# A change to a kernel

A Trainium2 kernel in Tile for eight cores. Each change is traced through the code before it is run; then its result is given, and at the end why.

## The inputs

From the reference program:

~~~python
kernel_name = 'mk_seq_preln_d1_jaxref_r8_7dae99'
_drawn_inputs = setup_float32
def setup_float32(seed: int=0):
    np.random.seed(seed)
    _w = jnp.asarray
    def _L0_attn_setup():
        import jax, jax.numpy as jnp
        import numpy as np
        import math
        DIM_EMB = 128
        DIM_QK = 128
        DIM_V = 128
        NORM_FACT = 1.0 / math.sqrt(DIM_EMB)
        key = jax.random.key(0)
        k0, k1, k2, k3 = jax.random.split(key, 4)
        x = jax.random.normal(k0, (4, 512, DIM_EMB), dtype=jnp.float32)
        s = 1.0 / math.sqrt(DIM_EMB)
        Wq = jax.random.uniform(k1, (DIM_QK, DIM_EMB), jnp.float32, -s, s)
        Wk = jax.random.uniform(k2, (DIM_QK, DIM_EMB), jnp.float32, -s, s)
        Wv = jax.random.uniform(k3, (DIM_V, DIM_EMB), jnp.float32, -s, s)
        return {'x': x, 'Wq': Wq, 'Wk': Wk, 'Wv': Wv}
    _L0_attn_in = _L0_attn_setup()
    def _L0_ffn_setup():
        import jax, jax.numpy as jnp
        import numpy as np
        B, S, D, E = (4, 256, 128, 8)
        H = 2 * D
        key = jax.random.key(0)
        ks = jax.random.split(key, 7)
        s_d = 1.0 / np.sqrt(D)
        s_h = 1.0 / np.sqrt(H)
        return {'x': jax.random.normal(ks[0], (B, S, D), dtype=jnp.float32), 'w_router': jax.random.normal(ks[1], (D, E), dtype=jnp.float32) * s_d, 'b_router': jnp.zeros((E,), dtype=jnp.float32), 'w1': jax.random.normal(ks[2], (E, D, H), dtype=jnp.float32) * s_d, 'b1': jnp.zeros((E, H), dtype=jnp.float32), 'w2': jax.random.normal(ks[3], (E, H, D), dtype=jnp.float32) * s_h, 'b2': jnp.zeros((E, D), dtype=jnp.float32)}
    _L0_ffn_in = _L0_ffn_setup()
    _d = {'L0_attn_x': _L0_attn_in['x'], 'L0_attn_Wq': _L0_attn_in['Wq'], 'L0_attn_Wk': _L0_attn_in['Wk'], 'L0_attn_Wv': _L0_attn_in['Wv'], 'L0_ffn_w_router': _L0_ffn_in['w_router'], 'L0_ffn_b_router': _L0_ffn_in['b_router'], 'L0_ffn_w1': _L0_ffn_in['w1'], 'L0_ffn_b1': _L0_ffn_in['b1'], 'L0_ffn_w2': _L0_ffn_in['w2'], 'L0_ffn_b2': _L0_ffn_in['b2']}
    _x0 = _d['L0_attn_x']
    _d['L0_attn_x'] = jax.random.normal(jax.random.fold_in(jax.random.key(0), 1), (4, 1024, 128), dtype=_x0.dtype)
    del _x0
    return _d
def setup_float32(seed=0):
    import zlib
    import numpy as np
    out = dict(_drawn_inputs(seed))
    spreads = {'L0_ffn_b_router': (0.0, 0.1), 'L0_ffn_b1': (0.0, 0.305), 'L0_ffn_b2': (0.0, 0.1)}
    factors = {}
    for name, (base, spread) in spreads.items():
        noise = np.random.default_rng([zlib.crc32(name.encode()), seed]).standard_normal(out[name].shape)
        drawn = base * np.exp(spread * noise) if base else spread * noise
        out[name] = jnp.asarray(drawn.astype(out[name].dtype))
    for name, factor in factors.items():
        out[name] = (out[name] * factor).astype(out[name].dtype)
    return out
def setup_inputs():
    return {k: jnp.asarray(v).astype(jnp.bfloat16) for k, v in setup_float32(0).items()}
~~~

## The kernel

This version passes the check below.

~~~python
import math
import concourse.bass as bass
from concourse import mybir
from concourse.kernels.custom_comms.operand import get_peer_info
from concourse.libnrt import PhysicalAddress, logical_to_physical_core_id
BF = mybir.dt.bfloat16
F32 = mybir.dt.float32
ACTF = mybir.ActivationFunctionType
ALU = mybir.AluOpType
AX = mybir.AxisListType
EPS = 1e-5
BIG = 1e30
I32 = mybir.dt.int32
PM = (5, 0)
NP = max(PM)
LO = min(PM)
GATED = {(0, 5), (1, 3), (1, 4), (1, 5)}
G0, G1 = 3, 6
ENG = (mybir.EngineType.PE, mybir.EngineType.Activation, mybir.EngineType.DVE)
ORDERED = {*ENG, mybir.EngineType.Pool}
NORM2 = 43.0
ON_POOL = {(0, 7), (1, 6), (1, 7)}
SPLIT = set()
R128 = math.sqrt(128.0)
def input_shard_spec():
    return {"L0_attn_x": (("core_a", "core_b"), None, None)}
def kernel(tc, ins, outs):
    nc = tc.nc
    out = outs[0]
    x = ins["L0_attn_x"]
    with (
        tc.sbuf_pool(name="const", bufs=1) as cp,
        tc.sbuf_pool(name="work", bufs=1) as wp,
        tc.psum_pool(name="ps", bufs=1) as pp,
    ):
        def acc(name, dt=F32):
            return pp.tile([128, 512 if dt == F32 else 1024], dt, name=name, tag="acc", bufs=8)
        x_sb = wp.tile([128, 8, 128], BF, name="x_sb")
        xv = x[0].rearrange("(h g p j) d -> h p g (j d)", h=2, g=2, p=128, j=2)
        for h in range(2):
            nc.sync.dma_start(
                out=x_sb[:, 4 * h : 4 * h + 4, :].rearrange("p (g j) d -> p g (j d)", g=2), in_=xv[h])
        nc.scalar.preload_act_table_set("natural_log_exp_and_others")
        wq = cp.tile([128, 128], BF, name="wq")
        wk = cp.tile([128, 128], BF, name="wk")
        wv = cp.tile([128, 128], BF, name="wv")
        nc.scalar.dma_start(out=wq[:], in_=ins["L0_attn_Wq"][:, :])
        nc.scalar.dma_start(out=wk[:], in_=ins["L0_attn_Wk"][:, :])
        nc.scalar.dma_start(out=wv[:], in_=ins["L0_attn_Wv"][:, :])
        b1n = cp.tile([8, 256], BF, name="b1n")
        nc.sync.dma_start(out=b1n[:], in_=ins["L0_ffn_b1"][:, :])
        w1 = cp.tile([128, 8, 256], BF, name="w1")
        w2 = cp.tile([128, 8, 2, 128], BF, name="w2")
        wr = cp.tile([128, 8], BF, name="wr")
        nc.sync.dma_start(out=w2[:], in_=ins["L0_ffn_w2"].rearrange("e (p c) d -> p e c d", c=2))
        nc.sync.dma_start(out=w1[:], in_=ins["L0_ffn_w1"].rearrange("e d h -> d e h"))
        nc.sync.dma_start(out=wr[:], in_=ins["L0_ffn_w_router"][:, :])
        zz = cp.tile([128, 512], BF, name="zz")
        nc.vector.memset(zz[:], 0.0)
        ones = cp.tile([128, 128], BF, name="ones")
        nc.vector.memset(ones[:], 1.0)
        epsc = cp.tile([128, 1], F32, name="epsc")
        nc.gpsimd.memset(epsc[:], EPS)
        ident = cp.tile([128, 128], BF, name="ident")
        nc.gpsimd.memset(ident[:], 0.0)
        nc.gpsimd.affine_select(
            out=ident[:], in_=ident[:], compare_op=ALU.not_equal, fill=1.0, base=0,
            pattern=[[-1, 128]], channel_multiplier=1,
        )
        def warm(n, name):
            d_ps = acc(name)
            for _ in range(n):
                nc.tensor.matmul(d_ps[:, 0:512], lhsT=zz[:, 0:128], rhs=zz[:], start=True, stop=True)
        every = [wp.tile([128, 7, 256], BF, name=f"every{g}") for g in range(2)]
        nc.gpsimd.memset(every[0][:], 0.0)
        nc.gpsimd.memset(every[1][:, 0:6, :], 0.0)
        b2p = cp.tile([128, 128], BF, name="b2p")
        nc.vector.memset(b2p[:].bitcast(F32), 0.0)
        nc.sync.dma_start(out=b2p[0:8, :], in_=ins["L0_ffn_b2"][:, :])
        brp = cp.tile([128, 8], BF, name="brp")
        nc.vector.memset(brp[:], 0.0)
        nc.sync.dma_start(out=brp[0:1, :], in_=ins["L0_ffn_b_router"][:].unsqueeze(0))
        xown = wp.tile([128, 4, 128], BF, name="xown")
        rev = cp.tile([128, 2, 8], F32, name="rev")
        pv = cp.tile([128, 1], F32, name="pv")
        eye = cp.tile([8, 8], F32, name="eye")
        neg = cp.tile([8, 8], F32, name="neg")
        pen = cp.tile([128, NP, 2, 128], BF, name="pen")
        b1t = cp.tile([128, 2, 8], F32, name="b1t")
        nb1 = cp.tile([128, 2, 8], F32, name="nb1")
        tab = [cp.tile([128, 128], BF, name=f"tab{q}") for q in range(2)]
        tf = [cp.tile([40, 128], F32, name=f"tf{q}") for q in range(2)]
        sel = cp.tile([128, 40], BF, name="sel")
        noth = cp.tile([128, 8, 8], BF, name="noth")
        rb1 = cp.tile([128, 8, 2], BF, name="rb1")
        radj = cp.tile([128, 8 - LO, 2, 40], BF, name="radj")
        for z in (sel, radj, pen, *tab):
            zf = z[:].bitcast(F32)
            nc.vector.memset(zf, 0.0)
        def constants():
            nc.gpsimd.iota(rev[:], pattern=[[0, 2], [-1, 8]], base=8, channel_multiplier=0,
                           allow_small_or_imprecise_dtypes=True)
            nc.gpsimd.memset(pv[:], -1.0)
            for r0 in (0, 32):
                nc.gpsimd.iota(pv[r0 : r0 + 8, :], pattern=[[0, 1]], base=8, channel_multiplier=-1,
                               allow_small_or_imprecise_dtypes=True)
            for r0 in (0, 32):
                nc.gpsimd.tensor_copy(sel[0:8, r0 : r0 + 8], ident[0:8, 0:8])
            nc.gpsimd.memset(noth[:], -1.0)
            nc.gpsimd.affine_select(out=noth[:], in_=noth[:], compare_op=ALU.not_equal, fill=0.0, base=0,
                                    pattern=[[1, 8], [-1, 8]], channel_multiplier=0)
            nc.gpsimd.memset(noth[:, G0:G1, :], 0.0)
            nc.gpsimd.affine_select(out=noth[:, G0:G1, :], in_=noth[:, G0:G1, :], compare_op=ALU.not_equal, fill=1.0,
                                    base=G0, pattern=[[1, G1 - G0], [-1, 8]], channel_multiplier=0)
        def bias_columns():
            b1_ps = acc("b1_ps", BF)
            for c in range(2):
                nc.tensor.transpose(
                    b1_ps[:, c * 8 : c * 8 + 8],
                    b1n[:].rearrange("e (p c) -> e c p", c=2)[:, c, :],
                    ident[0:8, 0:8],
                )
            return b1_ps
        def bias_rest(b1_ps):
            nc.vector.tensor_copy(b1t[:], b1_ps[:, 0:16].rearrange("p (c e) -> p c e", c=2))
            nc.gpsimd.tensor_scalar(out=rb1[:].rearrange("p e c -> p c e"), in0=b1t[:], scalar1=0.0, scalar2=None,
                                    op0=ALU.max)
            nc.gpsimd.tensor_copy(rb1[:, G0:G1, :].rearrange("p e c -> p c e"), b1t[:, :, G0:G1])
            nc.gpsimd.tensor_scalar(out=nb1[:], in0=b1t[:], scalar1=-1.0, scalar2=None, op0=ALU.mult)
            for r0 in (0, 32):
                nc.gpsimd.tensor_tensor(
                    out=radj[:, :, :, r0 : r0 + 8],
                    in0=rb1[:, LO:8, :].unsqueeze(3).to_broadcast([128, 8 - LO, 2, 8]),
                    in1=noth[:, LO:8, :].unsqueeze(2).to_broadcast([128, 8 - LO, 2, 8]), op=ALU.mult)
            nc.gpsimd.tensor_copy(eye[:], ident[0:8, 0:8])
            nc.gpsimd.tensor_scalar(out=neg[:], in0=eye[:], scalar1=-1.0, scalar2=BIG, op0=ALU.add, op1=ALU.mult)
            penalties(range(0, NP))
        def penalties(es):
            for e in es:
                nc.gpsimd.tensor_scalar(
                    out=pen[0:8, e, :, :], in0=b1n[:].rearrange("e (p c) -> e c p", c=2),
                    scalar1=eye[:, e : e + 1], scalar2=neg[:, e : e + 1], op0=ALU.mult, op1=ALU.add)
        tps = {}
        def bias_table(q, es):
            first = q not in tps
            if first:
                tps[q] = acc(f"t_ps{q}")
            if q == 0 and first:
                nc.tensor.matmul(tps[q][0:40, 0:128], lhsT=sel[:], rhs=b2p[:], start=True, stop=False)
            last = 7 if q == 0 else PM[0] - 1
            for e in es:
                for c in range(2):
                    nc.tensor.matmul(tps[q][0:40, 0:128], lhsT=radj[:, e - LO, c, :], rhs=w2[:, e, c, :],
                                     start=(q == 1 and first and e == es[0] and c == 0),
                                     stop=(e == last and c == 1))
            return tps[q]
        def copy_table(q, t_ps):
            nc.scalar.copy(tf[q][:], t_ps[0:40, 0:128])
        def split_table(q):
            if q == 1:
                nc.gpsimd.tensor_tensor(out=tf[1][:], in0=tf[1][:], in1=tf[0][:], op=ALU.add)
            nc.gpsimd.tensor_copy(tab[q][0:40, :], tf[q][:])
            nc.gpsimd.tensor_tensor(out=tab[q][32:40, :], in0=tf[q][32:40, :], in1=tab[q][32:40, :], op=ALU.subtract)
        st = wp.tile([128, 8, 3], F32, name="st")
        rs = wp.tile([128, 8], F32, name="rs")
        rl = wp.tile([128, 8], F32, name="rl")
        nm = wp.tile([128, 8], F32, name="nm")
        xh = wp.tile([128, 8, 128], BF, name="xh")
        xt = wp.tile([128, 1024], BF, name="xt")
        a_sb = cp.tile([128, 128], BF, name="a_sb")
        wvt = cp.tile([128, 128], BF, name="wvt")
        gt = wp.tile([128, 512], BF, name="gt")
        def xhat(j, eng):
            if eng is nc.scalar:
                nc.scalar.activation(xh[:, j, :], x_sb[:, j, :], ACTF.Identity,
                                     bias=nm[:, j : j + 1], scale=rs[:, j : j + 1])
            else:
                eng.tensor_scalar(
                    out=xh[:, j, :], in0=x_sb[:, j, :], scalar1=st[:, j, 1:2],
                    scalar2=rs[:, j : j + 1], op0=ALU.subtract, op1=ALU.mult)
        def neg_mean(h):
            hs = slice(4 * h, 4 * h + 4)
            nc.vector.scalar_tensor_tensor(out=nm[:, hs], in0=st[:, hs, 1], scalar=-1.0, in1=rs[:, hs],
                                           op0=ALU.mult, op1=ALU.mult)
        def front():
            half_pe = nc.tensor.partition_id() % 2
            half_g = nc.gpsimd.partition_id() % 2
            warm(6, "warm0")
            for h in range(2):
                hs = slice(4 * h, 4 * h + 4)
                for g in range(2 * h, 2 * h + 2):
                    nc.vector.bn_stats(
                        out=st[:, 2 * g : 2 * g + 2, :].rearrange("p t s -> p (t s)"),
                        in_=x_sb[:, 2 * g : 2 * g + 2, :].rearrange("p t d -> p d t"),
                    )
                nc.scalar.activation(rl[:, hs], st[:, hs, 2], ACTF.Ln, bias=epsc[:], scale=1.0 / 128.0)
                nc.scalar.activation(rs[:, hs], rl[:, hs], ACTF.Exp, scale=-0.5)
            neg_mean(0)
            for j in range(3):
                xhat(j, nc.vector)
            neg_mean(1)
            for j, eng in ((7, nc.gpsimd), (3, nc.scalar), (4, nc.vector), (5, nc.vector), (6, nc.scalar)):
                xhat(j, eng)
            nc.gpsimd.tensor_copy(xown[:], x_sb[:, bass.ds(half_g * 4, 4), :])
            nc.gpsimd.memset(every[1][:, 6, :], 0.0)
            constants()
            a_ps = acc("a_ps")
            nc.tensor.matmul(a_ps[:, 0:128], lhsT=wq[:], rhs=wk[:], start=True, stop=True)
            nc.scalar.copy(a_sb[:], a_ps[:, 0:128])
            xt_ps = [acc(f"xt_ps{h}", BF) for h in range(2)]
            for j in range(8):
                nc.tensor.transpose(xt_ps[j // 4][:, (j % 4) * 128 : (j % 4 + 1) * 128], xh[:, j, :], ident[:])
            wvt_ps = acc("wvt_ps", BF)
            nc.tensor.transpose(wvt_ps[:, 0:128], wv[:], ident[:])
            nc.vector.tensor_copy(xt[:, 0:512], xt_ps[0][:, 0:512])
            nc.vector.tensor_copy(xt[:, 512:1024], xt_ps[1][:, 0:512])
            b1_ps = bias_columns()
            warm(2, "warm1")
            for q, cpy in ((0, nc.scalar.copy), (1, nc.vector.tensor_copy)):
                g_ps = acc(f"g_ps{q}")
                nc.tensor.matmul(g_ps[:, 0:256], lhsT=a_sb[:], rhs=xt[:, bass.ds(half_pe * 512 + q * 256, 256)],
                                 start=True, stop=True)
                cpy(gt[:, 256 * q : 256 * q + 256], g_ps[:, 0:256])
            nc.vector.tensor_scalar(out=wvt[:], in0=wvt_ps[:, 0:128], scalar1=1.0 / R128, scalar2=None, op0=ALU.mult)
            warm(1, "warm2")
            bias_rest(b1_ps)
        va = wp.tile([128, 8, 129], BF, name="va")
        nc.gpsimd.memset(va[:, :, 128:129], 1.0)
        def values(h):
            v_ps = acc(f"v_ps{h}")
            for j in range(4):
                k = 4 * h + j
                nc.tensor.matmul(v_ps[:, j * 128 : (j + 1) * 128], lhsT=xt[:, k * 128 : (k + 1) * 128],
                                 rhs=wvt[:], start=True, stop=True)
            nc.vector.tensor_copy(va[:, 4 * h : 4 * h + 4, 0:128],
                                  v_ps[:].rearrange("p (a b) -> p a b", a=4))
        h1 = wp.tile([128, 4, 128], F32, name="h1")
        rc = wp.tile([128, 4], F32, name="rc")
        st2 = wp.tile([128, 4, 3], F32, name="st2")
        rs2 = wp.tile([128, 4], F32, name="rs2")
        rl2 = wp.tile([128, 4], F32, name="rl2")
        x2 = wp.tile([128, 4, 128], BF, name="x2")
        x2t = wp.tile([128, 512], BF, name="x2t")
        pt = wp.tile([128, 2, 8, 256], BF, name="pt")
        lmx = wp.tile([128, 4], F32, name="lmx")
        dl = wp.tile([128, 4, 8], F32, name="dl")
        sl = wp.tile([128, 4, 8], F32, name="sl")
        ixc = wp.tile([128, 4], BF, name="ixc")
        ex = wp.tile([128, 4, 8], F32, name="ex")
        pr = wp.tile([128, 4], F32, name="pr")
        prs = wp.tile([128, 4], F32, name="prs")
        oht = wp.tile([128, 512], BF, name="oht")
        ixp = {}
        x2m = wp.tile([128, 2, 8, 256], BF, name="x2m")
        hm = wp.tile([128, 2, 8, 2, 256], BF, name="hm")
        fin = [wp.tile([128, 256], BF, name=f"fin{g}") for g in range(2)]
        dg = wp.tile([128, 4, 128], BF, name="dg")
        mx = wp.tile([128, 4, 2], F32, name="mx")
        def true_max():
            for t in range(4):
                for kk in range(2):
                    l_ps = acc(f"l_ps{t}{kk}")
                    nc.tensor.matmul(l_ps[:], lhsT=gt[:, t * 128 : (t + 1) * 128],
                                     rhs=xt[:, kk * 512 : kk * 512 + 512], start=True, stop=True)
                    nc.vector.tensor_reduce(out=mx[:, t, kk : kk + 1], in_=l_ps[:], axis=AX.X, op=ALU.max)
                nc.vector.tensor_tensor(out=mx[:, t, 0:1], in0=mx[:, t, 0:1], in1=mx[:, t, 1:2], op=ALU.max)
                nc.vector.tensor_scalar(out=dg[:, t, :], in0=ident[:], scalar1=mx[:, t, 0:1], scalar2=-1.0,
                                        op0=ALU.mult, op1=ALU.mult)
        def logits(q, kk):
            lt_ps = acc(f"lt_ps{q}{kk}")
            for k2 in range(2):
                k = kk * 2 + k2
                nc.tensor.matmul(lt_ps[:, k2 * 256 : (k2 + 1) * 256], lhsT=xt[:, k * 128 : (k + 1) * 128],
                                 rhs=gt[:, q * 256 : (q + 1) * 256], start=True, stop=True)
            nc.scalar.activation(pt[:, q, 2 * kk : 2 * kk + 2, :].rearrange("p a b -> p (a b)"), lt_ps[:], ACTF.Exp)
        def shifted_logits(k):
            lt_ps = acc(f"ls_ps{k}")
            nc.tensor.matmul(lt_ps[:], lhsT=ones[:], rhs=dg[:].rearrange("p a b -> p (a b)"), start=True, stop=False)
            nc.tensor.matmul(lt_ps[:], lhsT=xt[:, k * 128 : (k + 1) * 128], rhs=gt[:], start=False, stop=True)
            nc.scalar.activation(pt[:, :, k, :], lt_ps[:].rearrange("p (q n) -> p q n", q=2), ACTF.Exp)
        ops = {}
        def slot(d, key, name, again):
            if not again:
                d[key] = acc(name)
            return d[key]
        def mix(t, again, ks=range(8)):
            q, i = t // 2, t % 2
            if ks[0] == 0:
                slot(ops, t, f"o_ps{t}", again and t > 1)
            for k in ks:
                nc.tensor.matmul(ops[t][:, 0:129], lhsT=pt[:, q, k, i * 128 : (i + 1) * 128], rhs=va[:, k, :],
                                 start=(k == 0), stop=(k == 7))
        def inverse(t):
            nc.vector.reciprocal(rc[:, t : t + 1], ops[t][:, 128:129])
        def residual(t):
            nc.vector.scalar_tensor_tensor(
                out=h1[:, t, :], in0=ops[t][:, 0:128], scalar=rc[:, t : t + 1], in1=xown[:, t, :],
                op0=ALU.mult, op1=ALU.add)
        hs = wp.tile([128, 4, 128], F32, name="hs")
        def residual_split(t):
            nc.scalar.activation(hs[:, t, :], ops[t][:, 0:128], ACTF.Copy, scale=rc[:, t : t + 1])
            nc.gpsimd.tensor_tensor(out=h1[:, t, :], in0=hs[:, t, :], in1=xown[:, t, :], op=ALU.add)
        def stats2(q):
            qs = slice(2 * q, 2 * q + 2)
            nc.vector.bn_stats(
                out=st2[:, qs, :].rearrange("p t s -> p (t s)"),
                in_=h1[:, qs, :].rearrange("p t d -> p d t"),
            )
        def xhat2(q):
            x2t_ps = acc(f"x2t_ps{q}", BF)
            for t in range(2 * q, 2 * q + 2):
                nc.vector.tensor_scalar(
                    out=x2[:, t, :], in0=h1[:, t, :], scalar1=st2[:, t, 1:2],
                    scalar2=rs2[:, t : t + 1], op0=ALU.subtract, op1=ALU.mult)
                nc.tensor.transpose(x2t_ps[:, (t - 2 * q) * 128 : (t - 2 * q + 1) * 128], x2[:, t, :], ident[:])
            return x2t_ps
        def evac2(q, x2t_ps):
            nc.vector.tensor_copy(x2t[:, 256 * q : 256 * q + 256], x2t_ps[:, 0:256])
        rps = {}
        def scores(q):
            r_ps = slot(rps, q, f"r_ps{q}", False)
            for t in range(2):
                rr = r_ps[:, t * 8 : t * 8 + 8]
                nc.tensor.matmul(rr, lhsT=x2t[:, q * 256 + t * 128 : q * 256 + (t + 1) * 128], rhs=wr[:],
                                 start=True, stop=False)
                nc.tensor.matmul(rr, lhsT=ones[:], rhs=brp[:], start=False, stop=True)
        def router(q):
            qs = slice(2 * q, 2 * q + 2)
            r_ps = rps[q]
            lg = r_ps[:, 0:16].rearrange("p (a b) -> p a b", a=2)
            nc.vector.tensor_reduce(out=lmx[:, qs], in_=lg, axis=AX.X, op=ALU.max)
            for t in range(2):
                nc.vector.scalar_tensor_tensor(out=sl[:, 2 * q + t, :], in0=lg[:, t, :],
                                               scalar=lmx[:, 2 * q + t : 2 * q + t + 1], in1=rev[:, 0, :],
                                               op0=ALU.is_ge, op1=ALU.mult)
            nc.vector.tensor_reduce(out=ixc[:, qs], in_=sl[:, qs, :], axis=AX.X, op=ALU.max)
            nc.vector.tensor_tensor(out=dl[:, qs, :], in0=lg, in1=lmx[:, qs].unsqueeze(2).to_broadcast([128, 2, 8]),
                                    op=ALU.subtract)
        ixs = wp.tile([128, 2, 256], BF, name="ixs")
        def copy_index(q):
            (nc.vector.tensor_copy if q else nc.scalar.copy)(ixs[:, q, :], ixp[q][:, 0:256])
        def index(q, again=False):
            ixp[q] = acc(f"ix_ps{q}", BF)
            for t in range(2):
                nc.tensor.transpose(ixp[q][:, t * 128 : (t + 1) * 128],
                                    ixc[:, 2 * q + t : 2 * q + t + 1].to_broadcast([128, 128]), ident[:])
        def onehot(q):
            nc.vector.tensor_scalar(out=oht[:, q * 256 : q * 256 + 256], in0=ixs[:, q, :] if q else ixp[q][:, 0:256], scalar1=pv[:],
                                    scalar2=None, op0=ALU.is_equal)
        def exps(q):
            qs = slice(2 * q, 2 * q + 2)
            nc.scalar.activation(ex[:, qs, :], dl[:, qs, :], ACTF.Exp)
        def prob(q):
            qs = slice(2 * q, 2 * q + 2)
            nc.vector.tensor_reduce(out=prs[:, qs], in_=ex[:, qs, :], axis=AX.X, op=ALU.add)
            nc.vector.reciprocal(pr[:, qs], prs[:, qs])
        w1v = w1[:].rearrange("p e (h c) -> p e c h", c=2)
        def gate(q, e):
            nc.vector.tensor_scalar(out=x2m[:, q, e, :], in0=ixs[:, q, :] if q else ixp[q][:, 0:256],
                                    scalar1=float(8 - e), scalar2=None, op0=ALU.is_equal)
        def masked(q, e):
            if (q, e) in ON_POOL:
                m = x2m[:, q, e, :]
                nc.gpsimd.tensor_scalar(out=m, in0=ixs[:, q, :], scalar1=float(8 - e), scalar2=None, op0=ALU.is_equal)
                nc.gpsimd.tensor_tensor(out=m, in0=m, in1=x2t[:, 256 * q : 256 * q + 256], op=ALU.mult)
                return
            nc.vector.scalar_tensor_tensor(
                out=x2m[:, q, e, :], in0=ixs[:, q, :], scalar=float(8 - e),
                in1=x2t[:, 256 * q : 256 * q + 256], op0=ALU.is_equal, op1=ALU.mult)
        def layer1(q, e):
            for c in range(2):
                if c == 0 or (q, e) in SPLIT:
                    hps[q, e, c] = acc(f"h_ps{q}{e}{c}")
                else:
                    hps[q, e, c] = hps[q, e, 0]
                rhs = x2t[:, 256 * q : 256 * q + 256] if (q, e) in GATED else x2m[:, q, e, :]
                nc.tensor.matmul(hps[q, e, c][:, c * 256 : c * 256 + 256], lhsT=w1v[:, e, c, :], rhs=rhs,
                                 start=True, stop=True)
        def relu1(q, e, cs=range(2)):
            for c in cs:
                hc = hps[q, e, c][:, c * 256 : c * 256 + 256]
                if (q, e) in GATED:
                    nc.vector.scalar_tensor_tensor(out=hm[:, q, e, c, :], in0=hc, scalar=nb1[:, c, e : e + 1],
                                                   in1=x2m[:, q, e, :], op0=ALU.max, op1=ALU.mult)
                elif c == 1 and (q, e) in SPLIT:
                    nc.vector.tensor_scalar(out=hm[:, q, e, c, :], in0=hc, scalar1=b1t[:, c, e : e + 1], scalar2=0.0,
                                            op0=ALU.add, op1=ALU.max)
                else:
                    nc.scalar.activation(hm[:, q, e, c, :], hc, ACTF.Relu, bias=b1t[:, c, e : e + 1])
        hps = {}
        def open1(q, e, again=False):
            hp = slot(hps, (q, e), f"h_ps{q}{e}", again)
            for c in range(2):
                nc.tensor.matmul(hp[:, c * 256 : c * 256 + 256], lhsT=w1v[:, e, c, :],
                                 rhs=x2t[:, 256 * q : 256 * q + 256], start=(c == 0), stop=False)
        def close1(q, e):
            hp = hps[q, e]
            for c in range(2):
                nc.tensor.matmul(hp[:, c * 256 : c * 256 + 256], lhsT=pen[:, e, c, :],
                                 rhs=oht[:, 256 * q : 256 * q + 256], start=False, stop=(c == 1))
            ho = hm[:, q, e, :, :].rearrange("p c n -> p (c n)")
            nc.scalar.activation(ho, hp[:], ACTF.Relu)
        yp = {}
        def layer2(q, e, last=False, ts=None):
            for t in range(2) if ts is None else ts:
                first = (q, t) not in yp
                if first:
                    yp[q, t] = acc(f"y_ps{q}{t}") if q or not t else yp[q, 0]
                yt = yp[q, t][:, t * 128 : t * 128 + 128]
                own = q == 1
                for c in range(2):
                    nc.tensor.matmul(yt, lhsT=hm[:, q, e, c, t * 128 : (t + 1) * 128], rhs=w2[:, e, c, :],
                                     start=(first and c == 0 and (own or t == 0)),
                                     stop=(last and c == 1 and (own or t == 1)))
        def lookup(q):
            for t in range(2):
                nc.tensor.matmul(yp[q, t][:, t * 128 : t * 128 + 128],
                                 lhsT=oht[:, q * 256 + t * 128 : q * 256 + (t + 1) * 128], rhs=tab[q][:],
                                 start=False, stop=False)
        def finish(q):
            for t in range(2):
                nc.vector.scalar_tensor_tensor(
                    out=fin[q][:, t * 128 : t * 128 + 128], in0=yp[q, t][:, t * 128 : t * 128 + 128],
                    scalar=pr[:, 2 * q + t : 2 * q + t + 1], in1=h1[:, 2 * q + t, :], op0=ALU.mult, op1=ALU.add)
        sq = wp.tile([128, 512], BF, name="sq")
        inr = wp.tile([128, 4], BF, name="inr")
        flag = wp.tile([128, 1], I32, name="flag")
        def squares():
            nc.vector.tensor_tensor(out=sq[:], in0=gt[:], in1=gt[:], op=ALU.mult)
        def norms():
            n_ps = acc("n_ps")
            for t in range(4):
                nc.tensor.matmul(n_ps[:, t : t + 1], lhsT=sq[:, t * 128 : (t + 1) * 128], rhs=ones[:, 0:1],
                                 start=True, stop=True)
            nc.vector.tensor_scalar(out=inr[:], in0=n_ps[:, 0:4], scalar1=NORM2, scalar2=None, op0=ALU.is_le)
        def verdict():
            c_ps = acc("c_ps")
            nc.tensor.matmul(c_ps[:, 0:4], lhsT=ones[:], rhs=inr[:], start=True, stop=True)
            with nc.allow_low_precision("integers up to 512"):
                nc.vector.tensor_reduce(out=flag[:], in_=c_ps[:, 0:4], axis=AX.X, op=ALU.add)
        def stats2_act(q):
            qs = slice(2 * q, 2 * q + 2)
            nc.scalar.activation(rl2[:, qs], st2[:, qs, 2], ACTF.Ln, bias=epsc[:], scale=1.0 / 128.0)
            nc.scalar.activation(rs2[:, qs], rl2[:, qs], ACTF.Exp, scale=-0.5)
        def attend(again):
            if again:
                true_max()
                for k in range(8):
                    shifted_logits(k)
            else:
                front()
                squares()
                logits(0, 0)
                logits(0, 1)
                values(0)
                logits(0, 2)
                norms()
                values(1)
                logits(0, 3)
                logits(1, 0)
                logits(1, 1)
                verdict()
                mix(0, again, range(4))
                mix(1, again, range(4))
            for t in range(2):
                mix(t, again, range(0 if again else 4, 8))
            for t in range(2):
                inverse(t)
            for t in range(2):
                residual(t)
            if not again:
                logits(1, 2)
                logits(1, 3)
                t_ps = bias_table(0, range(PM[0], 8))
            stats2(0)
            for k in range(0, 8, 2):
                mix(2, again, range(k, k + 2))
                mix(3, again, range(k, k + 2))
            if not again:
                nc.vector.tensor_copy(tf[0][:], t_ps[0:40, 0:128])
            good = None if again else nc.values_load(flag[0:1, 0:1], engines=ENG, min_val=0, max_val=512)
            stats2_act(0)
            return good
        def experts():
            bias_table(1, range(0, 2))
            xa = xhat2(0)
            inverse(2)
            inverse(3)
            residual_split(2)
            residual_split(3)
            split_table(0)
            bias_table(1, range(2, 4))
            evac2(0, xa)
            scores(0)
            for e in range(4):
                open1(0, e)
            router(0)
            index(0)
            open1(0, 4)
            tp = bias_table(1, range(4, 5))
            layer1(0, 5)
            stats2(1)
            onehot(0)
            gate(0, 5)
            stats2_act(1)
            copy_index(0)
            copy_table(1, tp)
            masked(0, 7)
            split_table(1)
            exps(0)
            close1(0, 0)
            close1(0, 1)
            xa = xhat2(1)
            close1(0, 2)
            relu1(0, 5, (0,))
            evac2(1, xa)
            masked(0, 6)
            relu1(0, 5, (1,))
            close1(0, 3)
            scores(1)
            layer2(0, 0)
            close1(0, 4)
            layer1(0, 6)
            router(1)
            prob(0)
            layer2(0, 1)
            layer1(1, 3)
            index(1)
            copy_index(1)
            relu1(0, 6)
            layer1(0, 7)
            relu1(0, 7)
            masked(1, 0)
            masked(1, 6)
            masked(1, 7)
            exps(1)
            gate(1, 3)
            masked(1, 1)
            relu1(1, 3)
            layer2(0, 5)
            layer2(0, 2)
            layer1(1, 0)
            relu1(1, 0)
            lookup(0)
            layer2(0, 3)
            layer1(1, 4)
            layer2(0, 4)
            layer1(1, 1)
            relu1(1, 1)
            gate(1, 4)
            masked(1, 2)
            relu1(1, 4)
            layer2(0, 6)
            layer1(1, 5)
            gate(1, 5)
            layer2(0, 7, True)
            finish(0)
            relu1(1, 5)
            layer1(1, 2)
            relu1(1, 2)
            layer2(1, 3)
            layer1(1, 6)
            relu1(1, 6)
            onehot(1)
            layer2(1, 0)
            layer1(1, 7)
            layer2(1, 4)
            prob(1)
            relu1(1, 7)
            layer2(1, 1)
            lookup(1)
            layer2(1, 5)
            layer2(1, 2)
            for t in range(2):
                for e in (6, 7):
                    layer2(1, e, e == 7, (t,))
            finish(1)
        with tc.manual_schedule(engines=ORDERED):
            good = attend(False)
            with tc.If(good < 512):
                attend(True)
            experts()
        ov = out.rearrange("b s d -> (b s d)").rearrange("(r g p f) -> g p r f", r=8, g=2, p=128)
        with tc.collective(replica_groups=[list(range(8))], shared_outs=[e[:] for e in every], sems=2) as cc:
            for arm in tc.SwitchCoreId([mybir.EngineType.Pool], n=128):
                rank = arm.logical % 8
                base = arm.logical - rank
                pas = [PhysicalAddress.from_phys(logical_to_physical_core_id(base + r, arm.node_id_4),
                                                 node_id=arm.node_id_4) for r in range(8)]
                for g in range(2):
                    if rank:
                        peer = get_peer_info(pas[rank], pas[0])
                        cc.remote_dma(every[g][:, rank - 1, :], fin[g][:], remote_sem=cc.sems[g],
                                      pid=peer.peer_pid, routing_id=peer.peer_routing_id, dma_engine_mask=peer.peer_dma_mask)
                    else:
                        if g == 0:
                            cc.wait_entry_barrier(synchronizes=[e[:] for e in every])
                        inc = sum(bin(get_peer_info(pas[r], pas[0]).peer_dma_mask).count("1")
                                  for r in range(1, 8))
                        cc.wait_inc(cc.sems[g], inc, acquire=[every[g][:]])
        with tc.manual_schedule(engines={mybir.EngineType.SP}):
            nc.sync.dma_start(out=ov[0][:, 0, :], in_=fin[0][:])
            nc.sync.dma_start(out=ov[0][:, 1:8, :], in_=every[0][:])
            nc.sync.dma_start(out=ov[1][:, 0, :], in_=fin[1][:])
            nc.sync.dma_start(out=ov[1][:, 1:8, :], in_=every[1][:])
~~~

## The check

Each version is built for the chip and then run in the instruction-level simulator with its race detector on. The run must end, and the outputs must be finite and agree with the reference within bounds. A version can fail by a data race, a semaphore race, a deadlock, NaN or inf, wrong values, a read of memory that it has not written, or a refusal by the build. The simulator fills memory that was never written with NaN and refuses most reads of bytes that still belong to an earlier tile. Tile gives a tile its slot at its first write; tiles of one tag take their slots in the order in which the code first writes them, while other ready work may be reordered; a deadlock over slots is found when the kernel is built.

## Change 1, to the kernel above

~~~diff
--- before.py
+++ after.py
@@ -49,6 +49,9 @@
         nc.scalar.dma_start(out=wv[:], in_=ins["L0_attn_Wv"][:, :])
         b1n = cp.tile([8, 256], BF, name="b1n")
         nc.sync.dma_start(out=b1n[:], in_=ins["L0_ffn_b1"][:, :])
+        b2p = cp.tile([128, 128], BF, name="b2p")
+        nc.vector.memset(b2p[:].bitcast(F32), 0.0)
+        nc.sync.dma_start(out=b2p[0:8, :], in_=ins["L0_ffn_b2"][:, :])
         w1 = cp.tile([128, 8, 256], BF, name="w1")
         w2 = cp.tile([128, 8, 2, 128], BF, name="w2")
         wr = cp.tile([128, 8], BF, name="wr")
@@ -72,11 +75,6 @@
             for _ in range(n):
                 nc.tensor.matmul(d_ps[:, 0:512], lhsT=zz[:, 0:128], rhs=zz[:], start=True, stop=True)
         every = [wp.tile([128, 7, 256], BF, name=f"every{g}") for g in range(2)]
-        nc.gpsimd.memset(every[0][:], 0.0)
-        nc.gpsimd.memset(every[1][:, 0:6, :], 0.0)
-        b2p = cp.tile([128, 128], BF, name="b2p")
-        nc.vector.memset(b2p[:].bitcast(F32), 0.0)
-        nc.sync.dma_start(out=b2p[0:8, :], in_=ins["L0_ffn_b2"][:, :])
         brp = cp.tile([128, 8], BF, name="brp")
         nc.vector.memset(brp[:], 0.0)
         nc.sync.dma_start(out=brp[0:1, :], in_=ins["L0_ffn_b_router"][:].unsqueeze(0))
@@ -89,7 +87,7 @@
         b1t = cp.tile([128, 2, 8], F32, name="b1t")
         nb1 = cp.tile([128, 2, 8], F32, name="nb1")
         tab = [cp.tile([128, 128], BF, name=f"tab{q}") for q in range(2)]
-        tf = [cp.tile([40, 128], F32, name=f"tf{q}") for q in range(2)]
+        tf = cp.tile([40, 2, 128], F32, name="tf")
         sel = cp.tile([128, 40], BF, name="sel")
         noth = cp.tile([128, 8, 8], BF, name="noth")
         rb1 = cp.tile([128, 8, 2], BF, name="rb1")
@@ -104,14 +102,20 @@
             for r0 in (0, 32):
                 nc.gpsimd.iota(pv[r0 : r0 + 8, :], pattern=[[0, 1]], base=8, channel_multiplier=-1,
                                allow_small_or_imprecise_dtypes=True)
-            for r0 in (0, 32):
-                nc.gpsimd.tensor_copy(sel[0:8, r0 : r0 + 8], ident[0:8, 0:8])
+            nc.gpsimd.tensor_copy(eye[:], ident[0:8, 0:8])
+            nc.gpsimd.tensor_scalar(out=neg[:], in0=eye[:], scalar1=-1.0, scalar2=BIG, op0=ALU.add, op1=ALU.mult)
+            nc.gpsimd.tensor_scalar(out=nb1[:], in0=b1t[:], scalar1=-1.0, scalar2=None, op0=ALU.mult)
+        def patterns():
+            nc.gpsimd.memset(every[0][:].bitcast(F32), 0.0)
             nc.gpsimd.memset(noth[:], -1.0)
             nc.gpsimd.affine_select(out=noth[:], in_=noth[:], compare_op=ALU.not_equal, fill=0.0, base=0,
                                     pattern=[[1, 8], [-1, 8]], channel_multiplier=0)
             nc.gpsimd.memset(noth[:, G0:G1, :], 0.0)
             nc.gpsimd.affine_select(out=noth[:, G0:G1, :], in_=noth[:, G0:G1, :], compare_op=ALU.not_equal, fill=1.0,
                                     base=G0, pattern=[[1, G1 - G0], [-1, 8]], channel_multiplier=0)
+            for r0 in (0, 32):
+                nc.gpsimd.tensor_copy(sel[0:8, r0 : r0 + 8], ident[0:8, 0:8])
+            nc.gpsimd.memset(every[1][:, 0:6, :].bitcast(F32), 0.0)
         def bias_columns():
             b1_ps = acc("b1_ps", BF)
             for c in range(2):
@@ -122,45 +126,39 @@
                 )
             return b1_ps
         def bias_rest(b1_ps):
-            nc.vector.tensor_copy(b1t[:], b1_ps[:, 0:16].rearrange("p (c e) -> p c e", c=2))
+            nc.scalar.copy(b1t[:], b1_ps[:, 0:16].rearrange("p (c e) -> p c e", c=2))
             nc.gpsimd.tensor_scalar(out=rb1[:].rearrange("p e c -> p c e"), in0=b1t[:], scalar1=0.0, scalar2=None,
                                     op0=ALU.max)
             nc.gpsimd.tensor_copy(rb1[:, G0:G1, :].rearrange("p e c -> p c e"), b1t[:, :, G0:G1])
-            nc.gpsimd.tensor_scalar(out=nb1[:], in0=b1t[:], scalar1=-1.0, scalar2=None, op0=ALU.mult)
             for r0 in (0, 32):
                 nc.gpsimd.tensor_tensor(
                     out=radj[:, :, :, r0 : r0 + 8],
                     in0=rb1[:, LO:8, :].unsqueeze(3).to_broadcast([128, 8 - LO, 2, 8]),
                     in1=noth[:, LO:8, :].unsqueeze(2).to_broadcast([128, 8 - LO, 2, 8]), op=ALU.mult)
-            nc.gpsimd.tensor_copy(eye[:], ident[0:8, 0:8])
-            nc.gpsimd.tensor_scalar(out=neg[:], in0=eye[:], scalar1=-1.0, scalar2=BIG, op0=ALU.add, op1=ALU.mult)
-            penalties(range(0, NP))
         def penalties(es):
             for e in es:
                 nc.gpsimd.tensor_scalar(
                     out=pen[0:8, e, :, :], in0=b1n[:].rearrange("e (p c) -> e c p", c=2),
                     scalar1=eye[:, e : e + 1], scalar2=neg[:, e : e + 1], op0=ALU.mult, op1=ALU.add)
-        tps = {}
-        def bias_table(q, es):
-            first = q not in tps
-            if first:
-                tps[q] = acc(f"t_ps{q}")
-            if q == 0 and first:
-                nc.tensor.matmul(tps[q][0:40, 0:128], lhsT=sel[:], rhs=b2p[:], start=True, stop=False)
-            last = 7 if q == 0 else PM[0] - 1
+        t_ps = []
+        def bias_table(q):
+            if not t_ps:
+                t_ps.append(acc("t_ps"))
+            ts = t_ps[0][0:40, q * 128 : q * 128 + 128]
+            if q == 0:
+                nc.tensor.matmul(ts, lhsT=sel[:], rhs=b2p[:], start=True, stop=False)
+            es = range(PM[0]) if q else range(PM[0], 8)
             for e in es:
                 for c in range(2):
-                    nc.tensor.matmul(tps[q][0:40, 0:128], lhsT=radj[:, e - LO, c, :], rhs=w2[:, e, c, :],
-                                     start=(q == 1 and first and e == es[0] and c == 0),
-                                     stop=(e == last and c == 1))
-            return tps[q]
-        def copy_table(q, t_ps):
-            nc.scalar.copy(tf[q][:], t_ps[0:40, 0:128])
+                    nc.tensor.matmul(ts, lhsT=radj[:, e - LO, c, :], rhs=w2[:, e, c, :],
+                                     start=(q == 1 and e == es[0] and c == 0), stop=(e == es[-1] and c == 1))
+        def copy_tables():
+            nc.vector.tensor_copy(tf[:], t_ps[0][0:40, 0:256].rearrange("p (q d) -> p q d", q=2))
         def split_table(q):
             if q == 1:
-                nc.gpsimd.tensor_tensor(out=tf[1][:], in0=tf[1][:], in1=tf[0][:], op=ALU.add)
-            nc.gpsimd.tensor_copy(tab[q][0:40, :], tf[q][:])
-            nc.gpsimd.tensor_tensor(out=tab[q][32:40, :], in0=tf[q][32:40, :], in1=tab[q][32:40, :], op=ALU.subtract)
+                nc.gpsimd.tensor_tensor(out=tf[:, 1, :], in0=tf[:, 1, :], in1=tf[:, 0, :], op=ALU.add)
+            nc.gpsimd.tensor_copy(tab[q][0:40, :], tf[:, q, :])
+            nc.gpsimd.tensor_tensor(out=tab[q][32:40, :], in0=tf[32:40, q, :], in1=tab[q][32:40, :], op=ALU.subtract)
         st = wp.tile([128, 8, 3], F32, name="st")
         rs = wp.tile([128, 8], F32, name="rs")
         rl = wp.tile([128, 8], F32, name="rl")
@@ -185,7 +183,10 @@
         def front():
             half_pe = nc.tensor.partition_id() % 2
             half_g = nc.gpsimd.partition_id() % 2
-            warm(6, "warm0")
+            patterns()
+            warm(3, "warm0")
+            bias_rest(bias_columns())
+            warm(3, "warm3")
             for h in range(2):
                 hs = slice(4 * h, 4 * h + 4)
                 for g in range(2 * h, 2 * h + 2):
@@ -202,7 +203,7 @@
             for j, eng in ((7, nc.gpsimd), (3, nc.scalar), (4, nc.vector), (5, nc.vector), (6, nc.scalar)):
                 xhat(j, eng)
             nc.gpsimd.tensor_copy(xown[:], x_sb[:, bass.ds(half_g * 4, 4), :])
-            nc.gpsimd.memset(every[1][:, 6, :], 0.0)
+            nc.gpsimd.memset(every[1][:, 6, :].bitcast(F32), 0.0)
             constants()
             a_ps = acc("a_ps")
             nc.tensor.matmul(a_ps[:, 0:128], lhsT=wq[:], rhs=wk[:], start=True, stop=True)
@@ -214,16 +215,14 @@
             nc.tensor.transpose(wvt_ps[:, 0:128], wv[:], ident[:])
             nc.vector.tensor_copy(xt[:, 0:512], xt_ps[0][:, 0:512])
             nc.vector.tensor_copy(xt[:, 512:1024], xt_ps[1][:, 0:512])
-            b1_ps = bias_columns()
-            warm(2, "warm1")
+            bias_table(0)
             for q, cpy in ((0, nc.scalar.copy), (1, nc.vector.tensor_copy)):
                 g_ps = acc(f"g_ps{q}")
                 nc.tensor.matmul(g_ps[:, 0:256], lhsT=a_sb[:], rhs=xt[:, bass.ds(half_pe * 512 + q * 256, 256)],
                                  start=True, stop=True)
                 cpy(gt[:, 256 * q : 256 * q + 256], g_ps[:, 0:256])
             nc.vector.tensor_scalar(out=wvt[:], in0=wvt_ps[:, 0:128], scalar1=1.0 / R128, scalar2=None, op0=ALU.mult)
-            warm(1, "warm2")
-            bias_rest(b1_ps)
+            bias_table(1)
         va = wp.tile([128, 8, 129], BF, name="va")
         nc.gpsimd.memset(va[:, :, 128:129], 1.0)
         def values(h):
@@ -450,6 +449,10 @@
             else:
                 front()
                 squares()
+                copy_tables()
+                penalties(range(0, NP))
+                split_table(0)
+                split_table(1)
                 logits(0, 0)
                 logits(0, 1)
                 values(0)
@@ -471,25 +474,19 @@
             if not again:
                 logits(1, 2)
                 logits(1, 3)
-                t_ps = bias_table(0, range(PM[0], 8))
             stats2(0)
             for k in range(0, 8, 2):
                 mix(2, again, range(k, k + 2))
                 mix(3, again, range(k, k + 2))
-            if not again:
-                nc.vector.tensor_copy(tf[0][:], t_ps[0:40, 0:128])
             good = None if again else nc.values_load(flag[0:1, 0:1], engines=ENG, min_val=0, max_val=512)
             stats2_act(0)
             return good
         def experts():
-            bias_table(1, range(0, 2))
             xa = xhat2(0)
             inverse(2)
             inverse(3)
             residual_split(2)
             residual_split(3)
-            split_table(0)
-            bias_table(1, range(2, 4))
             evac2(0, xa)
             scores(0)
             for e in range(4):
@@ -497,16 +494,13 @@
             router(0)
             index(0)
             open1(0, 4)
-            tp = bias_table(1, range(4, 5))
             layer1(0, 5)
             stats2(1)
             onehot(0)
             gate(0, 5)
             stats2_act(1)
             copy_index(0)
-            copy_table(1, tp)
             masked(0, 7)
-            split_table(1)
             exps(0)
             close1(0, 0)
             close1(0, 1)
@@ -539,10 +533,10 @@
             relu1(1, 3)
             layer2(0, 5)
             layer2(0, 2)
+            lookup(0)
+            layer2(0, 3)
             layer1(1, 0)
             relu1(1, 0)
-            lookup(0)
-            layer2(0, 3)
             layer1(1, 4)
             layer2(0, 4)
             layer1(1, 1)
@@ -568,9 +562,9 @@
             prob(1)
             relu1(1, 7)
             layer2(1, 1)
-            lookup(1)
             layer2(1, 5)
             layer2(1, 2)
+            lookup(1)
             for t in range(2):
                 for e in (6, 7):
                     layer2(1, e, e == 7, (t,))
~~~

### Trace

1. Hunks in order.
 - `b2p` (tile, DVE zero, SP load) moves ahead of `w1`/`w2`. The Pool memsets of `every[0]` and `every[1][:, 0:6, :]` leave their place.
 - `tf` becomes one `[40, 2, 128]` F32 tile.
 - `constants()` gains `eye`, `neg`, `nb1` and loses `noth` and `sel`. The new `patterns()` takes those and the `every` memsets, bitcast to F32.
 - `bias_rest` evacuates `b1_ps` on ACT and drops `nb1`, `eye`, `neg` and `penalties`.
 - `bias_table` uses one PSUM tile `t_ps` (tag acc), columns 0:128 and 128:256. `copy_tables` is one DVE copy, and `split_table` indexes `tf[:, q, :]`.
 - `front` runs `patterns`, then `bias_rest(bias_columns())` between two `warm(3)`. The tables run around the `g_ps` matmuls, replacing warm1 and warm2.
 - `attend` adds `copy_tables`, `penalties` and two `split_table` calls after `squares()`. The old table calls leave `attend` and `experts`.
 - `lookup(0)` and `layer2(0, 3)` move ahead of `layer1(1, 0)`. `lookup(1)` moves after `layer2(1, 2)`.

2. Names. Does a removed name survive? `tps`, `copy_table`, `tp` and `tf[0][:]` had their uses in the deleted lines: `t_ps = bias_table(0, range(PM[0], 8))`, `copy_table(1, tp)` and the DVE copy of `tf[0]`. With `t_ps = bias_table(...)` gone from `attend`, `t_ps` is the list in `kernel`, and `bias_table` only appends to it. The local `ts` in `bias_table` does not meet the parameter of `layer2`. `every` is bound before `front()` calls `patterns()`. Nothing dangles.

3. `b2p`. The memset covers all 128 rows and the DMA then overwrites rows 0:8. Both touch the same tile in that program order, so the dependency is tracked. The first reader, `rhs=b2p[:]` in `bias_table(0)`, comes later.

4. Early bias chain: who writes each operand before its read?
 - `bias_columns` reads `b1n` (SP load) and `ident` (Pool, written before any function is called).
 - ACT writes `b1t` with `nc.scalar.copy`; its source is a bf16 PSUM tile, and the Trainium skill's PSUM page lets ScalarE read any dtype at element alignment. The output is fp32 SBUF.
 - Pool reads `b1t` for `rb1`, never PSUM.
 - `radj` needs `rb1` and `noth`. `noth` is now in `patterns()`, called first in `front`. The zero of `radj` is in the `for z in (...)` loop, earlier still.
 - `nb1` in `constants()` reads `b1t`. `constants()` is called after `bias_rest`, so the write precedes the read.
 - `eye` then `neg` precede `penalties(range(0, NP))`, which runs after `front()`.
 All of these are written under the same names before they are read.

5. `sel`: zeroed by DVE, its 8x8 blocks at columns 0 and 32 copied in `patterns()`, and read in `bias_table(0)`. Columns 8:32 stay zero, as do those of `radj`, so all 40 output rows are written with finite numbers.

6. The bitcast memsets. `every[0][:]` is [128, 7, 256] bf16, giving 7x128 F32. `every[1][:, 0:6, :]` gives 6x128. `every[1][:, 6, :]` starts at element 1536, byte 3072, a multiple of 4, and gives 128 words. Together they cover each buffer fully. Can a peer's write race with a memset? The memsets still precede the collective in program order, and its `shared_outs=[e[:] for e in every]` covers both buffers. The placement is the same side of the collective as the `every[1][:, 6, :]` memset already in `front`. Ranks other than 0 read the zeros in the final DMAs, so every byte is written.

7. Two groups in one bank of `t_ps`. q=0: `sel` matmul start=True, then e=5,6,7 with c=0,1, stop at (7,1). q=1: e=0 c=0 start=True, the middle one e=2 c=0 with both flags false, stop at (4,1). The second start clears written-bits over the whole bank on the touched quadrants. Does that lose the q=0 sum? The skill's PSUM page says bits are cleared, not data, and the danger is only for a group still open. Group 0 has stopped before group 1 starts, since both are PE in order, and nothing adds to columns 0:128 afterwards. The `g_ps` matmuls between them use other tiles. The sums survive.

8. Table arithmetic. `copy_tables` reads `t_ps[0][0:40, 0:256]` as (q d), matching `tf[:]` [40, 2, 128]. q=0 holds b2 plus e=5..7; `split_table(1)` adds `tf[:, 0, :]` to e=0..4, where `radj` index e-LO is e. `tab[q][0:40]` is the bf16 value, then rows 32:40 become the remainder. `tf[32:40, q, :]` and `tab[q][32:40, :]` both start at partition 32. `split_table(0)` precedes the in-place add and only slice 1 is changed. The numbers equal the earlier ones.

9. Slots, tag acc, 8. First writes: warm0, b1, warm3, a, xt0, xt1, wvt, t (8 tiles), then g0, g1, lt00, lt01, v0, lt02, n, v1.
 - g0 can take warm0's slot. g1 can take b1's, released by the ACT copy, which is ACT's first work in `front`.
 - lt00 and lt01 take warm3 and a; v0 and lt02 take xt0 and xt1; for n and v1 the slots of g0, g1 and wvt are free by then, wvt's freed by the DVE scaling.
 - So v1 does not need t, which is freed by `copy_tables`. Could that copy wait on PE work behind v1? It needs `bias_table(1)`, earlier on PE, and on DVE it sits after `squares()`, which needs only `gt`. No cycle.
 - Later: lt03, lt10, lt11, c, o0, o1, lt12, lt13, o2, o3. Each release lies earlier in the code. The If branch meets no live `t_ps`.
 - Experts: after `open1(0, 4)` and `layer1(0, 5)` the live tiles are six hidden tiles and ix0, seven, since r0 is freed by `router(0)`. x2t_ps1 is the eighth. One live table tile fewer than before.

10. Cross-engine waiting in `front` under manual order. PE: warm0, b1 transposes, warm3, a, xt transposes, wvt, table 0, g0, g1, table 1. The xt transposes need `xhat(7)` on Pool, behind `patterns` and `bias_rest`. Those need `b1t` from ACT, which needs the b1 transposes, earlier on PE. ACT's b1t copy is ahead of its Ln, which waits on DVE stats; DVE waits on no table there. The table matmuls need `radj`, ahead of `xhat(7)` on Pool. Pool's later `split_table` waits for DVE's `copy_tables`, which waits for PE work not depending on it. Acyclic.

11. Moved lookups. `lookup(0)` needs `yp[0, t]`, opened by `layer2(0, 0)`, `oht` from `onehot(0)` and `tab[0]`, now written in `attend`. For t=1 the shared bank was started at t=0, and `layer2(0, 0)` already wrote its columns. `lookup(1)` follows `layer2(1, 3)` (opening) and `onehot(1)`, and precedes the stops in `layer2(1, 7, True)`. No first-write order changes. Sums are commutative within rounding.

12. Weighing. Every moved read has its writer earlier, and operand memories and engines are legal. The riskiest new access is the combined read of `t_ps` after a second start in its bank. It closes with `stop=(e == es[-1] and c == 1)` ending group 0 first, and with the single `copy_tables()`. Residual doubt lies in unseen builder handling of the bitcast slices. The forecast is a pass.

Verdict before the run: it passes the check (chance of passing: 88 in 100).

### Result

The version passed the check.

## Why change 1 passed

A near version read memory that it had not written, or went out of bounds:

~~~text
concourse.bass_interp.WorkerFailure: Worker process crashed during simulation: 1 (exit code 1), 2 (exit code 1), 3 (exit code 1), 4 (exit code 1), 5 (exit code 1), 6 (exit code 1), 7 (exit code 1), 8 (exit code 1)
Worker 1 raised RuntimeError: Attempt to read data for sbuf tensor tf_150 (id: 32) accessed memory that's uninitialized
(The other workers' errors are in this exception's `raised`, and on stderr.)
~~~

From that version to this one:

~~~diff
--- before.py
+++ after.py
@@ -106,7 +106,4 @@
             nc.gpsimd.tensor_scalar(out=neg[:], in0=eye[:], scalar1=-1.0, scalar2=BIG, op0=ALU.add, op1=ALU.mult)
             nc.gpsimd.tensor_scalar(out=nb1[:], in0=b1t[:], scalar1=-1.0, scalar2=None, op0=ALU.mult)
-            penalties(range(0, NP))
-            split_table(0)
-            split_table(1)
         def patterns():
             nc.gpsimd.memset(every[0][:].bitcast(F32), 0.0)
@@ -454,4 +451,7 @@
                 squares()
                 copy_tables()
+                penalties(range(0, NP))
+                split_table(0)
+                split_table(1)
                 logits(0, 0)
                 logits(0, 1)
~~~

The place most easily broken is the read of `tf`. The change merges both tables into one tile written by a single `copy_tables()`, and every `split_table` read depends on that write coming earlier in the code.

In `attend` the order is `front()`, `squares()`, `copy_tables()`, `penalties(range(0, NP))`, `split_table(0)`, `split_table(1)`. So `nc.vector.tensor_copy(tf[:], ...)` fills all of `[40, 2, 128]` before Pool reads a byte of it, and `front()` has by then issued `bias_table(0)` and `bias_table(1)`.

The near version called both splits at the end of `constants()`, which `front()` calls before either `bias_table`, and so before `copy_tables()`. A dependency is built from accesses already traced; a read traced ahead of its only writer has nothing to wait for. The message says this: a read of `tf_150` met uninitialized memory. The first such read in the code is likely `nc.gpsimd.tensor_copy(tab[q][0:40, :], tf[:, q, :])` with q=0; the message does not name the instruction.

The second group in the `t_ps` bank is safe by the PSUM page: a start clears bits, not data, and group 0 is complete by then.

On a chip. No chip run of this version is shown, and a pass in the simulator leaves that open.

The trace in hindsight. The forecast was right. Step 8 named the writer and reader of `tf`, and step 10 placed the splits after `copy_tables`; step 1's hunk list gives the order of the calls, and step 12 sums it up in "Every moved read has its writer earlier".

Step 4's "`ident` (Pool, written before any function is called)" holds for the helper functions that the kernel defines: none of them is called before the `affine_select` that completes `ident`. Step 9's "six hidden tiles and ix0, seven" recounts correctly: five from `open1`, one from `layer1(0, 5)`, one index tile.

The result settles the bitcast doubt of step 12 and the slot doubt of step 9 for the build.

To carry over. When a table's evacuation and its readers move between helper functions, expand the calls in order and check that the one copy that fills the SBUF tile is issued before every read of it, even where engines differ.
